# Embedding lookups, pairwise bilinear field interactions and a three-layer MLP

A Trainium2 kernel in raw Bass, and a series of changes to it. Each change is traced through the code, then its result is given.

The batch of 2048 rows is cut into four slices, and for each slice ten groups of four fields pass through 55 (source, destination) steps made of 100 units. The tensor engine fetches the two small-vocabulary groups by one-hot matmuls and transposes the gathered embeddings of the others into `misc`; the scalar engine takes them into `eT` and the high halves of `stack`, and the vector engine computes the low halves. Each unit is two or four matmuls into the three-slot PSUM `ring`, a vector multiply into the four-slot `prod`, and two selection matmuls that sum it into `zbank`. The previous slice's MLP and the next slice's lookups are interleaved among the steps at fixed step numbers. Every engine runs its own instruction stream, and counting semaphores such as `u_ready`, `multiplied`, `reduced`, `et_ready` and `elo_ready` order them.

## The inputs

The reference program's inputs, by name, type and shape:

~~~text
dense_ctx: float32 [2048, 16]
ids: int32 [2048, 40]
tbl_0: float32 [125000, 32]
tbl_1: float32 [1000, 32]
tbl_2: float32 [12500, 32]
tbl_3: float32 [12500, 32]
tbl_4: float32 [1000, 32]
tbl_5: float32 [12500, 32]
tbl_6: float32 [12500, 32]
tbl_7: float32 [12500, 32]
tbl_8: float32 [1000, 32]
tbl_9: float32 [1250, 32]
tbl_10: float32 [12500, 32]
tbl_11: float32 [1250, 32]
tbl_12: float32 [1250, 32]
tbl_13: float32 [12500, 32]
tbl_14: float32 [1250, 32]
tbl_15: float32 [125000, 32]
tbl_16: float32 [125000, 32]
tbl_17: float32 [1000, 32]
tbl_18: float32 [1000, 32]
tbl_19: float32 [1000, 32]
tbl_20: float32 [12500, 32]
tbl_21: float32 [1250, 32]
tbl_22: float32 [125000, 32]
tbl_23: float32 [12500, 32]
tbl_24: float32 [1250, 32]
tbl_25: float32 [125000, 32]
tbl_26: float32 [125000, 32]
tbl_27: float32 [1000, 32]
tbl_28: float32 [12500, 32]
tbl_29: float32 [1000, 32]
tbl_30: float32 [1000, 32]
tbl_31: float32 [1000, 32]
tbl_32: float32 [1250, 32]
tbl_33: float32 [1250, 32]
tbl_34: float32 [1000, 32]
tbl_35: float32 [1250, 32]
tbl_36: float32 [1250, 32]
tbl_37: float32 [12500, 32]
tbl_38: float32 [1000, 32]
tbl_39: float32 [1250, 32]
W_top1: float32 [796, 512]
b_top1: float32 [512]
W_top2: float32 [512, 256]
b_top2: float32 [256]
W_top3: float32 [256, 1]
L0_rec_W: float32 [780, 32, 32]
~~~

## The kernel

This version passes the check below.

~~~python
from contextlib import ExitStack
import numpy as np
import concourse.bass as bass
from concourse import mybir
P = 128
B = 2048
F = 40
D = 32
NS = 4
N = B // NS
NT = N // P
GS = P // D
NG = F // GS
OHG = 2
GG = NG - OHG
PV = 125
SLOT = 4
SPT = D // SLOT
STEPS = [(gs, gd) for gs in range(NG) for gd in range(gs + 1)]
ROW = [g * (g + 1) // 2 for g in range(NG + 1)]
OWN = [(3, 0, 0), (0, 1, 0), (0, 2, 0), (2, 3, 0), (1, 2, 1), (1, 3, 1)]
NJ = len(STEPS)
KT = (NJ + SPT - 1) // SPT
UNITS = [2 if gs != gd else 1 for gs, gd in STEPS]
UOFF = [sum(UNITS[:j]) for j in range(NJ + 1)]
NU = UOFF[-1]
LAST = NJ - 1
H1, H2 = 512, 256
RING = 3
PR = 4
WR = 5
WC = 4
NWC = (NJ + WC - 1) // WC
STAGES = 3
SR = 4
ZC = 3
OR = 4
DENSE = 16
SELW = D + (SPT - 1) * SLOT
ALU = mybir.AluOpType
ACT = mybir.ActivationFunctionType
F32, F32R, BF16, F16, I32 = (mybir.dt.float32, mybir.dt.float32r, mybir.dt.bfloat16, mybir.dt.float16,
                             mybir.dt.int32)
EARLY = 3
EARLY_TURN_AT = {2: 53}
TAKE_AT = [46, 51]
def turn_at(s, j):
    table = FIRST_TURN_AT if is_first(s) else TURN_AT
    return next((g for g in table if table[g] == j), None)
def lookups_at(s, j, kts):
    spread = FIRST_LOOKUP_AT if is_first(s) else LOOKUP_AT
    return [(g, k) for g, (a, b) in enumerate(spread) for k in range(kts[g]) if a + k * (b - a) // kts[g] == j]
def is_first(s):
    return isinstance(s, int) and s == 0
FIRST_TURN_AT = {3: 0, 4: 6, 5: 13, 6: 18, 7: 25, 8: 32, 9: 39}
TURN_AT = {3: 0, 4: 2, 5: 8, 6: 14, 7: 20, 8: 27, 9: 36}
FIRST_LOOKUP_AT = [(40, 46), (47, 52)]
LOOKUP_AT = [(37, 46), (47, 52)]
SPLIT_AT = {c: 8 + 2 * (c - KT) for c in range(KT, NWC)}
MLP_AT = [(3, 8), (9, 14), (15, 20), (21, 27), (28, 31), (31, 34), (34, 36)]
MLP_K = [KT] * (H1 // P) + [H1 // P] * (H2 // P) + [H2 // P]
NM = len(MLP_K)
ZCOPY_AT = 28
def mlp_at(j):
    return [(t, k) for t, (a, b) in enumerate(MLP_AT) for k in range(MLP_K[t])
            if a + k * (b - a) // MLP_K[t] == j]
def ring_slot(u):
    return 1 if u == NU - 1 else u % RING
def unit_before(u):
    return next(v for v in range(u - 1, -NU, -1) if ring_slot(v % NU) == ring_slot(u))
def stack_slot(g):
    return (g - 1) % (SR - 1) if g else SR - 1
def row_before(g):
    return next((back, r) for back, rows in ((0, range(g - 1, -1, -1)), (1, range(NG - 1, -1, -1)))
                for r in rows if stack_slot(r) == stack_slot(g))
def z_tile_done(j):
    return j // SPT if j % SPT == SPT - 1 or j == NJ - 1 else None
def build(nc, vocab, ids_oh, ids_g, ctxT, w_pairs, w1, w2, vecs, consts, tables, scratch,
          w_parts, out):
    kts = [vocab[g * GS] // PV for g in range(OHG)]
    KTM = max(kts)
    OHSTEPS = sum(kts)
    assert all(v == kts[i // GS] * PV for i, v in enumerate(vocab[:OHG * GS]))
    with ExitStack() as ctx:
        def sb(name, shape, dt):
            return ctx.enter_context(nc.sbuf_tensor(name, shape, dt))
        def sem(name):
            return ctx.enter_context(nc.semaphore(name))
        ring = ctx.enter_context(nc.psum_tensor("ring", [P, RING, 2, N], F32))
        zbank = ctx.enter_context(nc.psum_tensor("zbank", [P, N], F32))
        misc = ctx.enter_context(nc.psum_tensor("misc", [P, N], F32))
        wst = sb("wst", [P, WR, GS, P], F32R)
        stack = sb("stack", [P, SR, GS, N], F32R)
        ehi = sb("ehi", [P, N], F32R)
        elo = sb("elo", [P, N], F32R)
        w1s = sb("w1s", [P, KT, H1], F32)
        w2s = sb("w2s", [P, H1 // P, H2], F32)
        vec = sb("vec", [P, 8], F32)
        con = sb("con", [P, consts.shape[1]], F32)
        enat = sb("enat", [P, GG, NT, P], F32)
        eT = sb("eT", [P, NG, N], F32)
        idx = sb("idx", [P, GG, NT, GS], I32)
        idraw = sb("idraw", [P, OHG * GS * B // P], I32)
        idhalf = sb("idhalf", [P, OHG * GS * B // P], F16)
        idb = sb("idb", [P, OHG, GS, N], F16)
        hot = sb("hot", [P, OR, GS, N], BF16)
        tsplit = [sb(f"tsplit{g}", [P, 3, GS, kts[g], D], BF16) for g in range(OHG)]
        prod = sb("prod", [P, PR, 2, N], F32)
        zcur = sb("zcur", [P, ZC, N], F32)
        zprev = sb("zprev", [P, KT, N], F32)
        h1 = sb("h1", [P, H1 // P, N], F32)
        h2 = sb("h2", [P, H2 // P, N], F32)
        yrow = sb("yrow", [1, N], F32)
        dense = sb("dense", [DENSE, N], F32)
        def stage(g):
            return h1[:].rearrange("p k n -> p (k n)")[0:PV, (g % 2) * GS * KTM * D:(g % 2 + 1) * GS * KTM * D]\
                .rearrange("p (f k d) -> p f k d", f=GS, d=D)
        def rest(g):
            return h2[:].rearrange("p k n -> p (k n)")[0:PV, 0:GS * KTM * D].rearrange("p (f k d) -> p f k d", f=GS, d=D)
        def w_raw(c):
            return w1s[0:w_rows(c), c % KT]
        def w_part(c, part):
            return prod[0:w_rows(c), c, part] if c < PR else zprev[0:w_rows(c), part * STAGES + (c - PR) % STAGES]
        def w_rows(c):
            return min(WC, NJ - c * WC) * D
        sel = con[:, 0:SELW]
        dsel = con[0:DENSE, SELW:SELW + GS * D]
        c0 = SELW + GS * D
        vcol = [con[:, c0 + g * KTM:c0 + (g + 1) * KTM] for g in range(OHG)]
        ident = con[:, c0 + OHG * KTM:c0 + OHG * KTM + P]
        b1c, b2c, w3c = vec[:, 0:4], vec[:, 4:6], vec[:, 6:8]
        idraw_in = sem("idraw_in")
        idhalf_ready = sem("idhalf_ready")
        idhalf_out = sem("idhalf_out")
        con_in = sem("con_in")
        vec_in = sem("vec_in")
        wraw_in = [sem(f"wraw_in{c}") for c in range(NWC)]
        w_hi = sem("w_hi")
        w_lo = sem("w_lo")
        w_out = [sem(f"w_out{c}") for c in range(NWC)]
        w_in = [sem(f"w_in{i}") for i in range(WR)]
        elo_ready = sem("elo_ready")
        elo_stacked = sem("elo_stacked")
        stack_in = [sem(f"stack_in{i}") for i in range(SR)]
        w1_in = sem("w1_in")
        w2_in = sem("w2_in")
        table_in = [sem(f"table_in{g}") for g in range(OHG)]
        part_hi = sem("part_hi")
        part_rest = sem("part_rest")
        part_mid = sem("part_mid")
        part_lo = sem("part_lo")
        idb_in = [sem(f"idb_in{g}") for g in range(OHG)]
        idx_in = [sem(f"idx_in{g}") for g in range(GG)]
        gathered = [sem(f"gathered{g}") for g in range(GG)]
        dense_in = sem("dense_in")
        hot_ready = sem("hot_ready")
        hot_used = sem("hot_used")
        turned = sem("turned")
        mlp_ready = sem("mlp_ready")
        et_ready = sem("et_ready")
        ehi_stacked = sem("ehi_stacked")
        mlp_ev = sem("mlp_ev")
        u_ready = sem("u_ready")
        multiplied = sem("multiplied")
        reduced = sem("reduced")
        z_ev = sem("z_ev")
        z_moved = sem("z_moved")
        y_stored = sem("y_stored")
        pool_passed = sem("pool_passed")
        pe_passed = sem("pe_passed")
        def last_dst(t):
            return ring[:, t % RING, 0] if t else misc[:]
        block = ctx.enter_context(nc.Block())
        def stacks(s, g):
            per_slice = sum(stack_slot(r) == stack_slot(g) for r in range(NG))
            return 32 * (s * per_slice + sum(stack_slot(r) == stack_slot(g) for r in range(g + 1)))
        def wait_apart(eng, s, value, passed):
            eng.wait_ge(s, value)
            eng.sem_inc(passed, 1)
        @block.sync
        def _(sp):
            def load_raw(c):
                sp.dma_start(w_raw(c), w_pairs[c * WC * D:c * WC * D + w_rows(c)]).then_inc(wraw_in[c], 16)
            def load_ids_broadcast(s):
                for g in range(OHG):
                    src = scratch.rearrange("(g f s n) -> s g f n", g=OHG, f=GS, s=NS)[s, g]
                    sp.dma_start(idb[:, g], src.partition_broadcast(P)).then_inc(idb_in[g], 16)
            def load_indices(s, g):
                sp.wait_ge(gathered[g - OHG], s * (16 * NT * GS))
                sp.dma_start(idx[:, g - OHG], ids_g[s, :, g - OHG]).then_inc(idx_in[g - OHG], 16)
            def build_stack(s, g):
                slot = stack_slot(g)
                sp.wait_ge(ehi_stacked, s * NG + g + 1)
                sp.dma_start(stack[D:2 * D, slot].bitcast(F32), stack[0:D, slot].bitcast(F32)).then_inc(stack_in[slot], 16)
                sp.wait_ge(elo_stacked, s * NG + g + 1)
                sp.dma_start(stack[3 * D:4 * D, slot].bitcast(F32), stack[2 * D:3 * D, slot].bitcast(F32)).then_inc(stack_in[slot], 16)
            def slice_loads(s, last=False):
                if not last:
                    sp.wait_ge(hot_ready, s * OHSTEPS + OHSTEPS)
                    load_ids_broadcast(s + 1)
                    load_indices(s + 1, OHG)
                if not is_first(s):
                    sp.wait_ge(reduced, s * NU)
                    sp.dma_start(dense[:], ctxT[s]).then_inc(dense_in, 16)
                for j in range(NJ):
                    if is_first(s):
                        for c in SPLIT_AT:
                            if SPLIT_AT[c] == j:
                                store_parts(c)
                    g = turn_at(s, j)
                    if g is not None:
                        build_stack(s, g)
                        if not last:
                            load_indices(s + 1, g)
                if is_first(s):
                    sp.wait_ge(w_lo, NWC)
                    sp.dma_start(w1s[:], w1).then_inc(w1_in, 16)
                    sp.dma_start(w2s[:], w2).then_inc(w2_in, 16)
                if not last:
                    for g in range(EARLY):
                        build_stack(s + 1, g)
            def store_parts(c):
                sp.wait_ge(w_lo, c + 1)
                for part in range(2):
                    n = w_rows(c) // D
                    sp.dma_start(w_parts[c * WC:c * WC + n, part], w_part(c, part)).then_inc(w_out[c], 16)
                if c + KT < NWC:
                    load_raw(c + KT)
            sp.dma_start(idraw[:], ids_oh).then_inc(idraw_in, 16)
            load_raw(0)
            load_raw(1)
            sp.wait_ge(idhalf_ready, 1)
            sp.dma_start(scratch.rearrange("(p n) -> p n", p=P), idhalf[:]).then_inc(idhalf_out, 16)
            sp.dma_start(idx[:, 0], ids_g[0, :, 0]).then_inc(idx_in[0], 16)
            sp.dma_start(con[:], consts).then_inc(con_in, 16)
            load_raw(2)
            load_raw(3)
            sp.wait_ge(idhalf_out, 16)
            load_ids_broadcast(0)
            for c in range(4, KT):
                load_raw(c)
            for c in range(KT):
                store_parts(c)
            sp.dma_start(dense[:], ctxT[0]).then_inc(dense_in, 16)
            for g in range(EARLY):
                build_stack(0, g)
            sp.dma_start(vec[:], vecs).then_inc(vec_in, 16)
            slice_loads(0)
            with sp.Fori(1, NS - 1) as s:
                slice_loads(s)
            slice_loads(NS - 1, last=True)
        @block.gpsimd
        def _(pool):
            def gather_slice(s):
                for g in range(GG):
                    pool.wait_ge(idx_in[g], s * 16 + 16)
                    if not is_first(s):
                        wait_apart(pool, turned, (s - 1) * GG + g + 1, pool_passed)
                    for f in range(GS):
                        for t in range(NT):
                            pool.indirect_dma_start(
                                out=enat[:, g, t, f * D:(f + 1) * D], out_offset=None,
                                in_=tables[(OHG + g) * GS + f],
                                in_offset=bass.IndirectOffsetOnAxis(ap=idx[:, g, t, f:f + 1], axis=0),
                            ).then_inc(gathered[g], 16)
            gather_slice(0)
            with pool.Fori(1, NS) as s:
                gather_slice(s)
        @block.vector
        def _(dve):
            def split_tables(g):
                dve.wait_ge(part_hi, g + 1)
                if g:
                    dve.wait_ge(part_lo, g)
                nc.vector.tensor_tensor(rest(g), stage(g), tsplit[g][0:PV, 0], ALU.subtract).then_inc(part_rest, 1)
                dve.wait_ge(part_mid, g + 1)
                nc.vector.tensor_tensor(tsplit[g][0:PV, 2], rest(g), tsplit[g][0:PV, 1],
                                        ALU.subtract).then_inc(part_lo, 1)
            def build_hot(s, g, k):
                n = sum(kts[:g]) + k
                if k == 0:
                    dve.wait_ge(idb_in[g], s * 16 + 16)
                if n >= OR:
                    dve.wait_ge(hot_used, s * OHSTEPS + (n - OR + 1))
                elif n == 0 and not is_first(s):
                    dve.wait_ge(hot_used, s * OHSTEPS)
                nc.vector.tensor_scalar(hot[0:PV, n % OR], idb[0:PV, g], vcol[g][0:PV, k:k + 1],
                                        None, ALU.is_equal).then_inc(hot_ready, 1)
            def split_w(c):
                dve.wait_ge(w_hi, c + 1)
                if c >= PR + STAGES:
                    dve.wait_ge(w_out[c - STAGES], 16 * 2)
                nc.vector.tensor_tensor(w_part(c, 1).bitcast(F32R), w_raw(c), w_part(c, 0),
                                        ALU.subtract).then_inc(w_lo, 1)
            def low_parts(s, g):
                dve.wait_ge(et_ready, s * NG + g + 1)
                if g or not is_first(s):
                    dve.wait_ge(elo_stacked, s * NG + g)
                nc.vector.tensor_tensor(elo[:], eT[:, g], ehi[:].bitcast(F32),
                                        ALU.subtract).then_inc(elo_ready, 1)
            def multiply(s, last=False):
                for j, (gs, gd) in enumerate(STEPS):
                    if is_first(s):
                        for c in SPLIT_AT:
                            if SPLIT_AT[c] == j:
                                split_w(c)
                    if not last:
                        for g, k in lookups_at(s, j + 1, kts):
                            build_hot(s + 1, g, k)
                    for u in range(UOFF[j], UOFF[j + 1]):
                        dve.wait_ge(u_ready, s * NU + u + 1)
                        if u >= PR or not is_first(s):
                            dve.wait_ge(reduced, s * NU + (u - PR + 1))
                        elif u < PR:
                            dve.wait_ge(w_out[u], 16 * 2)
                        e_d = eT[:, gd:gd + 1, :].to_broadcast([P, 2, N])
                        nc.vector.tensor_tensor(prod[:, u % PR], ring[:, ring_slot(u)], e_d,
                                                ALU.mult).then_inc(multiplied, 1)
                    g = turn_at(s, j)
                    if g is not None:
                        low_parts(s, g)
                    if not last:
                        for g in EARLY_TURN_AT:
                            if EARLY_TURN_AT[g] == j:
                                low_parts(s + 1, g)
                        if j in TAKE_AT:
                            low_parts(s + 1, TAKE_AT.index(j))
            dve.wait_ge(idraw_in, 16)
            nc.vector.tensor_copy(idhalf[:], idraw[:]).then_inc(idhalf_ready, 1)
            for c in range(PR):
                split_w(c)
            for g in range(OHG):
                split_tables(g)
            dve.wait_ge(con_in, 16)
            for g in range(OHG):
                for k in range(kts[g]):
                    build_hot(0, g, k)
                if g == 0:
                    for c in range(PR, KT):
                        split_w(c)
            for g in range(EARLY):
                low_parts(0, g)
            multiply(0)
            with dve.Fori(1, NS - 1) as s:
                multiply(s)
            multiply(NS - 1, last=True)
        @block.scalar
        def _(act):
            def take_group(s, g):
                if not is_first(s):
                    act.wait_ge(multiplied, (s - 1) * NU + UOFF[ROW[NG - 1] + g + 1])
                nc.scalar.activation(ehi[:], misc[:], ACT.Copy)
                nc.scalar.activation(eT[:, g], misc[:], ACT.Copy).then_inc(et_ready, 1)
                back, row = row_before(g)
                if not (back and is_first(s)):
                    act.wait_ge(u_ready, (s - back) * NU + UOFF[ROW[row + 1]])
                act.wait_ge(et_ready, s * NG + g + 1)
                for f in range(GS):
                    cp = nc.scalar.activation(stack[0:D, stack_slot(g), f], eT[f * D:(f + 1) * D, g], ACT.Copy)
                cp.then_inc(ehi_stacked, 1)
                act.wait_ge(elo_ready, s * NG + g + 1)
                for f in range(GS):
                    cp = nc.scalar.activation(stack[2 * D:3 * D, stack_slot(g), f], elo[f * D:(f + 1) * D].bitcast(F32), ACT.Copy)
                cp.then_inc(elo_stacked, 1)
            def load_w(s, j):
                if is_first(s):
                    act.wait_ge(w_out[j // WC], 16 * 2)
                act.dma_start(wst[:, j % WR].bitcast(F32), w_parts[j].partition_broadcast(2)).then_inc(w_in[j % WR], 16)
            def split_w(c):
                act.wait_ge(wraw_in[c], 16)
                if c >= PR + STAGES:
                    act.wait_ge(w_out[c - STAGES], 16 * 2)
                nc.scalar.activation(w_part(c, 0).bitcast(F32R), w_raw(c), ACT.Copy).then_inc(w_hi, 1)
            def take_z(s, k):
                dst = zcur[:, k] if k < ZC else zprev[:, k]
                nc.scalar.activation(dst, zbank[:], ACT.Copy).then_inc(z_ev, 1)
            def take_mlp(t, done, src):
                act.wait_ge(mlp_ready, done + t + 1)
                if t < H1 // P:
                    nc.scalar.activation(h1[:, t], src, ACT.Relu, bias=b1c[:, t:t + 1]).then_inc(mlp_ev, 1)
                elif t < NM - 1:
                    m = t - H1 // P
                    nc.scalar.activation(h2[:, m], src, ACT.Relu, bias=b2c[:, m:m + 1]).then_inc(mlp_ev, 1)
                else:
                    nc.scalar.activation(yrow[:], src[0:1], ACT.Copy).then_inc(mlp_ev, 1)
            def store_y(s):
                act.wait_ge(mlp_ev, s * NM + NM)
                act.dma_start(out[s], yrow[:]).then_inc(y_stored, 16)
            def slice_copies(s, last=False):
                if not is_first(s):
                    act.wait_ge(reduced, s * NU)
                    take_z(s - 1, KT - 1)
                for j in range(NJ):
                    if is_first(s):
                        for c in SPLIT_AT:
                            if SPLIT_AT[c] == j:
                                split_w(c)
                    if j + WR < NJ or not last:
                        act.wait_ge(u_ready, s * NU + UOFF[j + 1])
                        load_w(s + (j + WR) // NJ, (j + WR) % NJ)
                    k = z_tile_done(j - 1) if j else None
                    if k is not None:
                        act.wait_ge(reduced, s * NU + UOFF[j])
                        take_z(s, k)
                    g = turn_at(s, j)
                    if g is not None:
                        act.wait_ge(turned, s * GG + (g - OHG + 1))
                        take_group(s, g)
                    for g in EARLY_TURN_AT:
                        if EARLY_TURN_AT[g] == j and not last:
                            act.wait_ge(turned, (s + 1) * GG + (g - OHG + 1))
                            take_group(s + 1, g)
                    if not is_first(s):
                        for t, k in mlp_at(j):
                            if k == MLP_K[t] - 1:
                                take_mlp(t, (s - 1) * NM, misc[:])
                                if t == NM - 1:
                                    store_y(s - 1)
                    if j == ZCOPY_AT:
                        if is_first(s):
                            for c in range(NWC - STAGES, NWC):
                                act.wait_ge(w_out[c], 16 * 2)
                        act.wait_ge(z_ev, s * KT + ZC)
                        nc.scalar.activation(zprev[:, 0:ZC], zcur[:], ACT.Copy).then_inc(z_moved, 1)
                    if j in TAKE_AT and not last:
                        g = TAKE_AT.index(j)
                        act.wait_ge(hot_used, (s + 1) * OHSTEPS + sum(kts[:g + 1]))
                        take_group(s + 1, g)
            for g in range(OHG):
                for f in range(GS):
                    act.dma_start(stage(g)[:, f], tables[g * GS + f].rearrange("(p k) d -> p k d", k=kts[g]))\
                       .then_inc(table_in[g], 16)
            for c in range(PR):
                split_w(c)
            for g in range(OHG):
                act.wait_ge(table_in[g], 16 * GS)
                nc.scalar.activation(tsplit[g][0:PV, 0], stage(g), ACT.Copy).then_inc(part_hi, 1)
                act.wait_ge(part_rest, g + 1)
                nc.scalar.activation(tsplit[g][0:PV, 1], rest(g), ACT.Copy).then_inc(part_mid, 1)
            for g in range(1, GG):
                act.dma_start(idx[:, g], ids_g[0, :, g]).then_inc(idx_in[g], 16)
            for c in range(PR, KT):
                split_w(c)
            for g in range(EARLY):
                if g < OHG:
                    act.wait_ge(hot_used, sum(kts[:g + 1]))
                else:
                    act.wait_ge(turned, g - OHG + 1)
                take_group(0, g)
                if g == 0:
                    for j in range(WR):
                        load_w(0, j)
            slice_copies(0)
            act.wait_ge(vec_in, 16)
            with act.Fori(1, NS - 1) as s:
                slice_copies(s)
            slice_copies(NS - 1, last=True)
            act.wait_ge(reduced, NS * NU)
            take_z(NS - 1, KT - 1)
            for t in range(NM):
                take_mlp(t, (NS - 1) * NM, last_dst(t))
            store_y(NS - 1)
            act.wait_ge(y_stored, NS * 16)
        @block.tensor
        def _(pe):
            def look_up(s, g, k):
                n = sum(kts[:g]) + k
                if k == 0 and is_first(s):
                    pe.wait_ge(part_lo, g + 1)
                pe.wait_ge(hot_ready, s * OHSTEPS + n + 1)
                for part in range(3):
                    for f in range(GS):
                        mm = nc.tensor.matmul(misc[f * D:(f + 1) * D], tsplit[g][0:PV, part, f, k],
                                              hot[0:PV, n % OR, f], start=(k == 0 and part == 0),
                                              stop=(k == kts[g] - 1 and part == 2))
                mm.then_inc(hot_used, 1)
            def turn(s, g):
                pe.wait_ge(gathered[g - OHG], s * (16 * NT * GS) + 16 * NT * GS)
                for t in range(NT):
                    mm = nc.tensor.transpose(misc[:, t * P:(t + 1) * P], enat[:, g - OHG, t], ident)
                mm.then_inc(turned, 1)
            def make_unit(s, u):
                j = next(i for i in range(NJ) if UOFF[i + 1] > u)
                gs, gd = STEPS[j]
                h = u - UOFF[j]
                if h == 0:
                    if gd == 0:
                        pe.wait_ge(stack_in[stack_slot(gs)], stacks(s, gs))
                    pe.wait_ge(w_in[j % WR], (s * (NJ // WR) + j // WR + 1) * 16)
                v = unit_before(u)
                if v >= 0 or not is_first(s):
                    pe.wait_ge(multiplied, s * NU + v + 1)
                if gs != gd:
                    parts = [(2 * h + i, i) for i in range(2)]
                else:
                    parts = [(a, i) for i in range(2) for a in sorted({a for a, d, half in OWN if half == i})]
                for n, (a, i) in enumerate(parts):
                    mm = nc.tensor.matmul(ring[:, ring_slot(u), i], wst[:, j % WR, a], stack[:, stack_slot(gs), a],
                                          start=(n == 0 or parts[n - 1][1] != i),
                                          stop=(n == len(parts) - 1 or parts[n + 1][1] != i))
                mm.then_inc(u_ready, 1)
            def reduce(s, j):
                gs, gd = STEPS[j]
                k, m = j // SPT, j % SPT
                pick = sel[:, SELW - D - m * SLOT:SELW - m * SLOT]
                if m == 0 and (k or not is_first(s)):
                    pe.wait_ge(z_ev, s * KT + k)
                in_tile = range(k * SPT, j)
                last = z_tile_done(j) is not None
                if last and k == KT - 1:
                    if is_first(s):
                        pe.wait_ge(dense_in, 16)
                    else:
                        wait_apart(pe, dense_in, s * 16 + 16, pe_passed)
                    for a in range(GS):
                        nc.tensor.matmul(zbank[a * D:(a + 1) * D], dsel[:, a * D:(a + 1) * D], dense[:],
                                         start=False, stop=(gs == gd and a >= 2), skip_group_check=True)
                u = UOFF[j]
                if gs != gd:
                    for h in range(2):
                        pe.wait_ge(multiplied, s * NU + u + h + 1)
                        for i in range(2):
                            a = 2 * h + i
                            fresh = m == 0 or (a >= 2 and all(STEPS[q][0] == STEPS[q][1] for q in in_tile))
                            mm = nc.tensor.matmul(zbank[a * D:(a + 1) * D], pick, prod[:, (u + h) % PR, i],
                                                  start=fresh, stop=last, skip_group_check=True)
                        mm.then_inc(reduced, 1)
                else:
                    pe.wait_ge(multiplied, s * NU + u + 1)
                    for i in range(2):
                        mm = nc.tensor.matmul(zbank[i * D:(i + 1) * D], pick, prod[:, u % PR, i],
                                              start=(m == 0), stop=last, skip_group_check=True)
                    mm.then_inc(reduced, 1)
            def mlp(s, t, k, dst):
                if t < H1 // P:
                    if t == 0 and k == 0:
                        pe.wait_ge(z_moved, s + 1)
                    if t == 0 and k >= ZC:
                        pe.wait_ge(z_ev, s * KT + k + 1)
                    w, x = w1s[:, k, t * P:(t + 1) * P], zprev[:, k]
                elif t < NM - 1:
                    if k == 0:
                        pe.wait_ge(mlp_ev, s * NM + H1 // P)
                    m = t - H1 // P
                    w, x = w2s[:, k, m * P:(m + 1) * P], h1[:, k]
                else:
                    if k == 0:
                        pe.wait_ge(mlp_ev, s * NM + NM - 1)
                    w, x, dst = w3c[:, k:k + 1], h2[:, k], dst[0:1]
                mm = nc.tensor.matmul(dst, w, x, start=(k == 0), stop=(k == MLP_K[t] - 1))
                if k == MLP_K[t] - 1:
                    mm.then_inc(mlp_ready, 1)
            def slice_steps(s, last=False):
                misc_free = (et_ready, s * NG + EARLY)
                for j in range(NJ):
                    if j < LAST:
                        make_unit(s, UOFF[j + 1])
                    elif not last:
                        make_unit(s + 1, 0)
                    if j:
                        reduce(s, j - 1)
                    elif not is_first(s):
                        reduce(s - 1, LAST)
                    if j < LAST and UNITS[j + 1] == 2:
                        make_unit(s, UOFF[j + 1] + 1)
                    g = turn_at(s, j)
                    if g is not None:
                        pe.wait_ge(*misc_free)
                        turn(s, g)
                        misc_free = (et_ready, s * NG + g + 1)
                    for g in EARLY_TURN_AT:
                        if EARLY_TURN_AT[g] == j and not last:
                            pe.wait_ge(*misc_free)
                            turn(s + 1, g)
                            misc_free = (et_ready, (s + 1) * NG + g + 1)
                    if not is_first(s):
                        for t, k in mlp_at(j):
                            if k == 0:
                                pe.wait_ge(*misc_free)
                                misc_free = (mlp_ev, (s - 1) * NM + t + 1)
                            mlp(s - 1, t, k, misc[:])
                    if not last:
                        for g, k in lookups_at(s, j, kts):
                            if k == 0:
                                pe.wait_ge(*misc_free)
                                misc_free = (et_ready, (s + 1) * NG + g + 1)
                            look_up(s + 1, g, k)
                    elif LAST - KT < j < LAST:
                        if j == LAST - KT + 1:
                            pe.wait_ge(*misc_free)
                        mlp(s, 0, j - (LAST - KT + 1), last_dst(0))
            pe.wait_ge(con_in, 16)
            for g in range(EARLY):
                if g:
                    pe.wait_ge(et_ready, g)
                if g < OHG:
                    for k in range(kts[g]):
                        look_up(0, g, k)
                else:
                    make_unit(0, 0)
                    turn(0, g)
            slice_steps(0)
            pe.wait_ge(w1_in, 16)
            pe.wait_ge(w2_in, 16)
            pe.wait_ge(vec_in, 16)
            with pe.Fori(1, NS - 1) as s:
                slice_steps(s)
            slice_steps(NS - 1, last=True)
            reduce(NS - 1, LAST)
            for t in range(NM):
                if t == 1:
                    pe.wait_ge(multiplied, NS * NU)
                if t > RING:
                    pe.wait_ge(mlp_ev, (NS - 1) * NM + t - RING + 1)
                for k in range(0 if t else KT - 1, MLP_K[t]):
                    mlp(NS - 1, t, k, last_dst(t))
def field_order(vocab):
    small = sorted((f for f in range(F) if vocab[f] % PV == 0), key=lambda f: (vocab[f], f))[:OHG * GS]
    return small + [f for f in range(F) if f not in small]
def pair_index(i, j):
    return i * (2 * F - i - 1) // 2 + (j - i - 1)
def lay_out_pairs(W, order):
    def mat(src, dst):
        return W[pair_index(src, dst)] if src < dst else W[pair_index(dst, src)].T
    pairs = np.zeros((NJ, D, GS, GS, D), W.dtype)
    for j, (gs, gd) in enumerate(STEPS):
        for a in range(GS):
            for b in range(GS):
                if gs != gd or any((a, b) == own[:2] for own in OWN):
                    pairs[j, :, a, b] = mat(order[gs * GS + a], order[gd * GS + b])
    return pairs.reshape(NJ * D, GS * P)
def top_rows(order):
    rows = np.zeros((P, KT), np.int64)
    for j, (gs, gd) in enumerate(STEPS):
        k, m = j // SPT, j % SPT
        for a in range(GS):
            for q in range(GS):
                if gs != gd:
                    pair = (order[gs * GS + a], order[gd * GS + q])
                elif any((q, a) == own[1:] for own in OWN):
                    source = next(own[0] for own in OWN if (q, a) == own[1:])
                    pair = (order[gs * GS + source], order[gs * GS + q])
                else:
                    continue
                rows[a * D + m * SLOT + q, k] = pair_index(min(pair), max(pair))
    for a in range(GS):
        for r in range(SLOT):
            rows[a * D + (SPT - 1) * SLOT + r, KT - 1] = F * (F - 1) // 2 + a * SLOT + r
    return rows
def constants(kts):
    KTM = max(kts)
    sel = np.zeros((P, SELW), np.float32)
    sel[np.arange(P), SELW - D + np.arange(P) // D] = 1
    dsel = np.zeros((P, GS * D), np.float32)
    for r in range(DENSE):
        dsel[r, (r // SLOT) * D + (SPT - 1) * SLOT + r % SLOT] = 1
    vcol = np.zeros((P, len(kts), KTM), np.float32)
    for g, k in enumerate(kts):
        vcol[:, g, :k] = np.arange(P)[:, None] * k + np.arange(k)
    return np.concatenate([sel, dsel, vcol.reshape(P, -1), np.eye(P, dtype=np.float32)], axis=1)
def kernel(dense_ctx, ids, W_top1, b_top1, W_top2, b_top2, W_top3, L0_rec_W, **tables):
    import numpy as _np
    import concourse.bacc as _bacc
    from concourse import mybir as _mybir
    from concourse.bass_utils import run_bass_kernel_spmd as _run
    tabs = [_np.asarray(tables[f"tbl_{f}"]) for f in range(F)]
    order = field_order([t.shape[0] for t in tabs])
    vocab = [tabs[f].shape[0] for f in order]
    kts = [vocab[g * GS] // PV for g in range(OHG)]
    idT = _np.asarray(ids).T[order]
    noh = OHG * GS
    w_pairs = lay_out_pairs(_np.asarray(L0_rec_W), order)
    arrays = {
        "ids_oh": idT[:noh].reshape(P, -1),
        "ids_g": idT[noh:].reshape(GG, GS, NS, NT, P).transpose(2, 4, 0, 3, 1),
        "ctxT": _np.asarray(dense_ctx).reshape(NS, N, DENSE).transpose(0, 2, 1),
        "w_pairs": w_pairs,
        "w1": _np.asarray(W_top1)[top_rows(order)],
        "w2": _np.asarray(W_top2).reshape(H1 // P, P, H2).transpose(1, 0, 2),
        "vecs": _np.concatenate([_np.asarray(x).reshape(-1, P).T for x in (b_top1, b_top2, W_top3)], axis=1),
        "consts": constants(kts),
    }
    for i, f in enumerate(order):
        arrays[f"table{i}"] = tabs[f]
    arrays = {k: _np.ascontiguousarray(v) for k, v in arrays.items()}
    nc = _bacc.Bacc("TRN2", target_bir_lowering=False, num_devices=1)
    ap = {k: nc.dram_tensor(k, v.shape, _mybir.dt.from_np(v.dtype), kind="ExternalInput").ap()
          for k, v in arrays.items()}
    scratch = nc.dram_tensor("scratch", (noh * B,), F16, kind="Internal").ap()
    w_parts = nc.dram_tensor("w_parts", (NJ, 2, D, GS * P), F32, kind="Internal").ap()
    out = nc.dram_tensor("y", (NS, 1, N), F32, kind="ExternalOutput").ap()
    build(nc, vocab, ap["ids_oh"], ap["ids_g"], ap["ctxT"], ap["w_pairs"], ap["w1"], ap["w2"], ap["vecs"],
          ap["consts"], [ap[f"table{i}"] for i in range(F)], scratch, w_parts, out)
    r = _run(nc, [arrays], core_ids=[0])
    return r.results[0]["y"].reshape(B, 1)
~~~

## The check

Each version is built for the chip and then run in the instruction-level simulator with its race detector on. The run must end, and the outputs must be finite and agree with the reference within bounds. A version can fail by a data race (a PSUM bank conflict among them), a semaphore race, a deadlock, NaN or inf, wrong values, a read of memory that it has not written, or a refusal by the build. The simulator fills memory that was never written with NaN and refuses most reads of bytes that still belong to an earlier tile.

## Change 1, to the kernel above

~~~diff
--- before.py
+++ after.py
@@ -321,10 +321,10 @@
                         low_parts(s, g)
                     if not last:
                         for g in EARLY_TURN_AT:
-                            if EARLY_TURN_AT[g] == j:
+                            if EARLY_TURN_AT[g] == j - 1:
                                 low_parts(s + 1, g)
-                        if j in TAKE_AT:
-                            low_parts(s + 1, TAKE_AT.index(j))
+                        if j - 1 in TAKE_AT:
+                            low_parts(s + 1, TAKE_AT.index(j - 1))
             dve.wait_ge(idraw_in, 16)
             nc.vector.tensor_copy(idhalf[:], idraw[:]).then_inc(idhalf_ready, 1)
             for c in range(PR):
~~~

The change makes `dve` run `low_parts` for the next slice's first three groups one step later, after the multiplies of the step following each `TAKE_AT` or `EARLY_TURN_AT` step. Two things are to be checked: whether `dve` can finish that following step's multiplies while `act` waits on `elo_ready` in `take_group`, and whether `ehi` and `eT[:, g]` keep the group's values until the later subtraction reads them.

`act` enters `take_group(s + 1, g)` at iterations 46, 51 and 53 and then stands at its `elo_ready` wait. Weights run `WR` = 5 steps ahead, so those of steps 47, 52 and 54 were requested at iterations 42, 47 and 49. `pe` makes units 85 and 86 at iteration 46, 95 and 96 at 51, and 99 at 53 ahead of the turn there. Units 86, 96 and 99 need `reduced` of 83, 93 and 96 in the slice, given by `reduce` of steps 45, 50 and 52 in those same iterations. At step 47 `build_hot` needs only group 0's lookups: `rest(g)` fits `h2` only for `kts` up to 8, so steps 47 and 48 hold at most four lookups. None of this needs `act` to move.

`ehi` is written only inside `take_group`, and `act` is still inside that call until `low_parts` increments `elo_ready`. `eT[:, g]` is written by one `take_group` per slice. `low_parts` waits for `et_ready` of `(s + 1) * NG + g + 1`, so the later subtraction reads that group's values.

Verdict: it passes the check.

Result: the version passed the check.

## Change 2, on top of change 1

~~~diff
--- before.py
+++ after.py
@@ -34,7 +34,7 @@
 STAGES = 3
 SR = 4
 ZC = 3
-OR = 4
+OR = 6
 DENSE = 16
 SELW = D + (SPT - 1) * SLOT
 ALU = mybir.AluOpType
@@ -42,6 +42,7 @@
 F32, F32R, BF16, F16, I32 = (mybir.dt.float32, mybir.dt.float32r, mybir.dt.bfloat16, mybir.dt.float16,
                              mybir.dt.int32)
 EARLY = 3
+HOT_LEAD = 2
 EARLY_TURN_AT = {2: 53}
 TAKE_AT = [46, 51]
 def turn_at(s, j):
@@ -305,7 +306,7 @@
                             if SPLIT_AT[c] == j:
                                 split_w(c)
                     if not last:
-                        for g, k in lookups_at(s, j + 1, kts):
+                        for g, k in lookups_at(s, j + HOT_LEAD, kts):
                             build_hot(s + 1, g, k)
                     for u in range(UOFF[j], UOFF[j + 1]):
                         dve.wait_ge(u_ready, s * NU + u + 1)
@@ -316,15 +317,16 @@
                         e_d = eT[:, gd:gd + 1, :].to_broadcast([P, 2, N])
                         nc.vector.tensor_tensor(prod[:, u % PR], ring[:, ring_slot(u)], e_d,
                                                 ALU.mult).then_inc(multiplied, 1)
-                    g = turn_at(s, j)
-                    if g is not None:
-                        low_parts(s, g)
-                    if not last:
-                        for g in EARLY_TURN_AT:
-                            if EARLY_TURN_AT[g] == j - 1:
-                                low_parts(s + 1, g)
-                        if j - 1 in TAKE_AT:
-                            low_parts(s + 1, TAKE_AT.index(j - 1))
+                        if u == UOFF[j]:
+                            g = turn_at(s, j - 1)
+                            if g is not None:
+                                low_parts(s, g)
+                            if not last:
+                                for g in EARLY_TURN_AT:
+                                    if EARLY_TURN_AT[g] == j - 1:
+                                        low_parts(s + 1, g)
+                                if j - 1 in TAKE_AT:
+                                    low_parts(s + 1, TAKE_AT.index(j - 1))
             dve.wait_ge(idraw_in, 16)
             nc.vector.tensor_copy(idhalf[:], idraw[:]).then_inc(idhalf_ready, 1)
             for c in range(PR):
~~~

The change deepens `hot` to six slots, builds one-hots two steps ahead through `HOT_LEAD`, and moves every `low_parts` in `multiply` behind the next step's first unit. Two things are to be checked: whether each `build_hot` wait on `hot_used` can be met by lookups not depending on later `dve` work, and whether `split_w` and `low_parts` on `dve` follow an order that `act`'s `w_hi` increments and `elo_ready` waits allow.

`build_hot` at step j serves lookups of step j + 2 and, with `OR = 6`, needs the lookup six earlier. `rest(g)` fits `h2` only for `kts` up to 8, so three consecutive steps hold at most five lookups. The one needed lies at step j - 1 or before, which `pe` reaches on multiplies through step j - 1. This wait can be met, and slice 0 builds nothing for the next slice before step 38.

In slice 0 `FIRST_TURN_AT` puts group 5 at step 13 and `SPLIT_AT` puts chunk 10 at step 14. At iteration 13 `act` is in `take_group(0, 5)`, waiting for `elo_ready` of 6; groups 0 to 4 gave 5. The sixth comes from `low_parts(0, 5)`, now behind the first unit of `dve` step 14. That step opens with `split_w(10)`, which waits for `w_hi` of 11; chunks 0 to 9 gave 10. The eleventh is `act`'s own `split_w(10)`, at the top of its iteration 14.

Groups 3 and 4 land at steps 1 and 7, where no chunk is split, so the circle first closes here.

Verdict: it deadlocks.

Result: the version deadlocked.

~~~text
DeadlockException: Deadlock detected!
simulate(): machine quiescent with 9 timeline(s) still parked — deadlock:
  Core 0: DVE waits for ACT, ACT waits for DVE.
  The program has branches, so an instruction said to be still to come may never run.
  Core 0: DVE is stuck at I-1353 (EventSemaphore, just before kernel.py:294): w_hi (Sem119) is 10 and must be >= 11. ACT I-2776 (Activation, kernel.py:375) would add 1, but comes 5 instructions after I-2770, where ACT is stuck; 3 more instructions would add to it.
  Core 0: ACT is stuck at I-2770 (Activation, kernel.py:365): elo_ready (Sem140) is 5 and must be >= 6. DVE I-1360 (TensorTensor, kernel.py:300) would add 1, but comes 5 instructions after I-1353, where DVE is stuck; 24 more instructions would add to it.
[cut]
~~~

## Change 3, to the kernel above

~~~diff
--- before.py
+++ after.py
@@ -52,15 +52,24 @@
     return [(g, k) for g, (a, b) in enumerate(spread) for k in range(kts[g]) if a + k * (b - a) // kts[g] == j]
 def is_first(s):
     return isinstance(s, int) and s == 0
-FIRST_TURN_AT = {3: 0, 4: 6, 5: 13, 6: 18, 7: 25, 8: 32, 9: 39}
-TURN_AT = {3: 0, 4: 2, 5: 8, 6: 14, 7: 20, 8: 27, 9: 36}
-FIRST_LOOKUP_AT = [(40, 46), (47, 52)]
-LOOKUP_AT = [(37, 46), (47, 52)]
+def take_at(s, j):
+    return next((g for g, (a, b) in enumerate(FIRST_LOOKUP_AT if is_first(s) else LOOKUP_AT) if b - 1 == j), None)
+def nth(s, g):
+    steps = [(step, 0, group) for group, step in FIRST_TURN_AT.items()]
+    steps += [(step, 1, group) for group, step in EARLY_TURN_AT.items()]
+    steps += [(b - 1, 1, group) for group, (a, b) in enumerate(FIRST_LOOKUP_AT)]
+    order = [(slice_, group) for _, slice_, group in sorted(steps)]
+    return EARLY + order.index((s, g)) if isinstance(s, int) and (s, g) in order else s * NG + g
+FIRST_TURN_AT = {3: 0, 4: 5, 5: 10, 6: 16, 7: 23, 8: 30, 9: 38}
+TURN_AT = {3: 0, 4: 2, 5: 8, 6: 16, 7: 22, 8: 28, 9: 32}
+FIRST_LOOKUP_AT = [(24, 30), (31, 36)]
+LOOKUP_AT = [(33, 41), (44, 49)]
+MOVE_AT = {0: 47, 1: 50}
 SPLIT_AT = {c: 8 + 2 * (c - KT) for c in range(KT, NWC)}
-MLP_AT = [(3, 8), (9, 14), (15, 20), (21, 27), (28, 31), (31, 34), (34, 36)]
+MLP_AT = [(3, 8), (9, 16), (17, 22), (23, 28), (29, 32), (41, 43), (43, 44)]
 MLP_K = [KT] * (H1 // P) + [H1 // P] * (H2 // P) + [H2 // P]
 NM = len(MLP_K)
-ZCOPY_AT = 28
+ZCOPY_AT = 29
 def mlp_at(j):
     return [(t, k) for t, (a, b) in enumerate(MLP_AT) for k in range(MLP_K[t])
             if a + k * (b - a) // MLP_K[t] == j]
@@ -99,6 +108,7 @@
         con = sb("con", [P, consts.shape[1]], F32)
         enat = sb("enat", [P, GG, NT, P], F32)
         eT = sb("eT", [P, NG, N], F32)
+        enext = sb("enext", [P, OHG, N], F32)
         idx = sb("idx", [P, GG, NT, GS], I32)
         idraw = sb("idraw", [P, OHG * GS * B // P], I32)
         idhalf = sb("idhalf", [P, OHG * GS * B // P], F16)
~~~

The change rewrites the turn, lookup, MLP and `ZCOPY_AT` schedules, and adds `take_at`, `nth`, `MOVE_AT` and the buffer `enext`. Two things are to be checked: whether `mlp` has finished reading `zprev` for the previous slice before the copy at `ZCOPY_AT` overwrites it, and whether each `misc_free` wait on `et_ready` after a lookup is met by a `take_group` that `act` reaches without `pe`'s later steps.

The first MLP layer reads `zprev` in tiles t = 0 to 3. Tile 3 has `MLP_AT` entry (23, 28), so its seventh matmul falls at step 27. `act` takes it at iteration 27 after waiting for `mlp_ready`, which that matmul increments, and matmuls complete in program order. The copy at iteration 29 therefore follows every read.

In slice 0 `pe` runs `look_up(1, 0, 0)` at step 24 and sets `misc_free` to `et_ready` of 11. The next user of `misc` is `turn(0, 8)` at step 30, which waits for that 11. Groups 0 to 7 of slice 0 have given 8. The ninth is `take_group(0, 8)`, which `act` enters at iteration 30 only after `turned` reaches 7; turns of groups 2 to 7 gave 6, and the seventh is the turn `pe` is holding back. The eleventh is `take_group(1, 0)`, still at iteration 46 by `TAKE_AT`. Neither engine moves.

Slices 1 and 2 hold a second circle: the MLP tile at step 41 waits for `take_group(s + 1, 0)`, whose iteration needs units `pe` makes at step 45. Slice 0 stops first.

Verdict: it deadlocks.

Result: the version deadlocked.

~~~text
DeadlockException: Deadlock detected!
simulate(): machine quiescent with 7 timeline(s) still parked — deadlock:
  Core 0: PE waits for ACT, ACT waits for PE.
  The program has branches, so an instruction said to be still to come may never run.
  Core 0: PE is stuck at I-4532 (EventSemaphore, just before kernel.py:490): et_ready (Sem177) is 8 and must be >= 11. ACT I-2886 (Activation, kernel.py:363) would add 1, but comes 1 instruction after I-2885, where ACT is stuck; 21 more instructions would add to it.
  Core 0: ACT is stuck at I-2885 (Activation, kernel.py:362): turned (Sem175) is 6 and must be >= 7. PE I-4536 (Matmult, kernel.py:490) would add 1, but comes 4 instructions after I-4532, where PE is stuck; 17 more instructions would add to it.
[cut]
~~~
